# Re-splitting the batch into 256, 256, 512, 512, 512 wide tiles, with a deeper gather ring and smaller transpose staging buffers

A Trainium2 kernel in raw Bass, reviewed for correctness before it was run.

## The reference

~~~python
import numpy as np
import jax
import jax.numpy as jnp
def _softmax(x, axis=-1):
    return jax.nn.softmax(x, axis=axis)
def _gelu(x):
    return jax.nn.gelu(x, approximate=True)
def _silu(x):
    return jax.nn.silu(x)
def _sigmoid(x):
    return jax.nn.sigmoid(x)
def _layernorm(x, axis=-1, eps=1e-05):
    m = jnp.mean(x, axis=axis, keepdims=True)
    v = jnp.var(x, axis=axis, keepdims=True)
    return (x - m) / jnp.sqrt(v + eps)
def _scatter_add(tgt, idx, src, axis=0):
    return tgt.at[idx].add(src)
def _segment_sum(src, seg, n):
    return jax.ops.segment_sum(src, seg, n)
kernel_name = 'mk_dlrm_tower_d1_rec_r8_a5f555'
def setup_inputs(seed: int=0):
    np.random.seed(seed)
    _w = jnp.asarray
    def _rec_inputs():
        import jax
        import jax.numpy as jnp
        _tk = jax.random.key(seed)
        dense_ctx = jax.random.normal(jax.random.fold_in(_tk, 190), (2048, 16), jnp.float32)
        ids = jnp.stack([jax.random.randint(jax.random.fold_in(_tk, 200 + f), (2048,), 0, v, jnp.int32) for f, v in enumerate([1000, 125000, 1250, 12500, 12500, 1250, 1000, 1000, 12500, 12500, 125000, 12500, 125000, 12500, 1250, 1000, 1250, 1250, 12500, 1000, 12500, 1000, 1000, 1000, 1000, 1000, 1250, 1250, 1000, 1000, 1000, 1000])], axis=1)
        tbl_0 = 0.05 * jax.random.normal(jax.random.fold_in(_tk, 500 + 0), (1000, 64), jnp.float32)
        tbl_1 = 0.05 * jax.random.normal(jax.random.fold_in(_tk, 500 + 1), (125000, 64), jnp.float32)
        tbl_2 = 0.05 * jax.random.normal(jax.random.fold_in(_tk, 500 + 2), (1250, 64), jnp.float32)
        tbl_3 = 0.05 * jax.random.normal(jax.random.fold_in(_tk, 500 + 3), (12500, 64), jnp.float32)
        tbl_4 = 0.05 * jax.random.normal(jax.random.fold_in(_tk, 500 + 4), (12500, 64), jnp.float32)
        tbl_5 = 0.05 * jax.random.normal(jax.random.fold_in(_tk, 500 + 5), (1250, 64), jnp.float32)
        tbl_6 = 0.05 * jax.random.normal(jax.random.fold_in(_tk, 500 + 6), (1000, 64), jnp.float32)
        tbl_7 = 0.05 * jax.random.normal(jax.random.fold_in(_tk, 500 + 7), (1000, 64), jnp.float32)
        tbl_8 = 0.05 * jax.random.normal(jax.random.fold_in(_tk, 500 + 8), (12500, 64), jnp.float32)
        tbl_9 = 0.05 * jax.random.normal(jax.random.fold_in(_tk, 500 + 9), (12500, 64), jnp.float32)
        tbl_10 = 0.05 * jax.random.normal(jax.random.fold_in(_tk, 500 + 10), (125000, 64), jnp.float32)
        tbl_11 = 0.05 * jax.random.normal(jax.random.fold_in(_tk, 500 + 11), (12500, 64), jnp.float32)
        tbl_12 = 0.05 * jax.random.normal(jax.random.fold_in(_tk, 500 + 12), (125000, 64), jnp.float32)
        tbl_13 = 0.05 * jax.random.normal(jax.random.fold_in(_tk, 500 + 13), (12500, 64), jnp.float32)
        tbl_14 = 0.05 * jax.random.normal(jax.random.fold_in(_tk, 500 + 14), (1250, 64), jnp.float32)
        tbl_15 = 0.05 * jax.random.normal(jax.random.fold_in(_tk, 500 + 15), (1000, 64), jnp.float32)
        tbl_16 = 0.05 * jax.random.normal(jax.random.fold_in(_tk, 500 + 16), (1250, 64), jnp.float32)
        tbl_17 = 0.05 * jax.random.normal(jax.random.fold_in(_tk, 500 + 17), (1250, 64), jnp.float32)
        tbl_18 = 0.05 * jax.random.normal(jax.random.fold_in(_tk, 500 + 18), (12500, 64), jnp.float32)
        tbl_19 = 0.05 * jax.random.normal(jax.random.fold_in(_tk, 500 + 19), (1000, 64), jnp.float32)
        tbl_20 = 0.05 * jax.random.normal(jax.random.fold_in(_tk, 500 + 20), (12500, 64), jnp.float32)
        tbl_21 = 0.05 * jax.random.normal(jax.random.fold_in(_tk, 500 + 21), (1000, 64), jnp.float32)
        tbl_22 = 0.05 * jax.random.normal(jax.random.fold_in(_tk, 500 + 22), (1000, 64), jnp.float32)
        tbl_23 = 0.05 * jax.random.normal(jax.random.fold_in(_tk, 500 + 23), (1000, 64), jnp.float32)
        tbl_24 = 0.05 * jax.random.normal(jax.random.fold_in(_tk, 500 + 24), (1000, 64), jnp.float32)
        tbl_25 = 0.05 * jax.random.normal(jax.random.fold_in(_tk, 500 + 25), (1000, 64), jnp.float32)
        tbl_26 = 0.05 * jax.random.normal(jax.random.fold_in(_tk, 500 + 26), (1250, 64), jnp.float32)
        tbl_27 = 0.05 * jax.random.normal(jax.random.fold_in(_tk, 500 + 27), (1250, 64), jnp.float32)
        tbl_28 = 0.05 * jax.random.normal(jax.random.fold_in(_tk, 500 + 28), (1000, 64), jnp.float32)
        tbl_29 = 0.05 * jax.random.normal(jax.random.fold_in(_tk, 500 + 29), (1000, 64), jnp.float32)
        tbl_30 = 0.05 * jax.random.normal(jax.random.fold_in(_tk, 500 + 30), (1000, 64), jnp.float32)
        tbl_31 = 0.05 * jax.random.normal(jax.random.fold_in(_tk, 500 + 31), (1000, 64), jnp.float32)
        _rk = jax.random.fold_in(_tk, 7)
        W_top1 = 0.0428746 * jax.random.normal(jax.random.fold_in(_tk, 801), (544, 512), jnp.float32)
        W_top2 = 0.0441942 * jax.random.normal(jax.random.fold_in(_tk, 802), (512, 256), jnp.float32)
        W_top3 = 0.0625 * jax.random.normal(jax.random.fold_in(_tk, 803), (256, 1), jnp.float32)
        b_top1 = jnp.zeros((512,), jnp.float32)
        b_top2 = jnp.zeros((256,), jnp.float32)
        return (dense_ctx, ids, tbl_0, tbl_1, tbl_2, tbl_3, tbl_4, tbl_5, tbl_6, tbl_7, tbl_8, tbl_9, tbl_10, tbl_11, tbl_12, tbl_13, tbl_14, tbl_15, tbl_16, tbl_17, tbl_18, tbl_19, tbl_20, tbl_21, tbl_22, tbl_23, tbl_24, tbl_25, tbl_26, tbl_27, tbl_28, tbl_29, tbl_30, tbl_31, W_top1, b_top1, W_top2, b_top2, W_top3)
    dense_ctx, ids, tbl_0, tbl_1, tbl_2, tbl_3, tbl_4, tbl_5, tbl_6, tbl_7, tbl_8, tbl_9, tbl_10, tbl_11, tbl_12, tbl_13, tbl_14, tbl_15, tbl_16, tbl_17, tbl_18, tbl_19, tbl_20, tbl_21, tbl_22, tbl_23, tbl_24, tbl_25, tbl_26, tbl_27, tbl_28, tbl_29, tbl_30, tbl_31, W_top1, b_top1, W_top2, b_top2, W_top3 = _rec_inputs()
    def _L0_rec_setup():
        import jax, jax.numpy as jnp
        import numpy as np
        B, F, D = (512, 32, 64)
        II, JJ = np.triu_indices(F, k=1)
        P = II.shape[0]
        key = jax.random.key(seed)
        kx, kk = jax.random.split(key)
        x = jax.random.normal(kx, (B, F, D), dtype=jnp.float32)
        kernels = jax.random.normal(kk, (P, D, D), dtype=jnp.float32) * 0.001
        return {'x': x, 'kernels': kernels}
    _L0_rec_all = _L0_rec_setup()
    _L0_rec_in = {k: v for k, v in _L0_rec_all.items() if k in ('kernels',)}
    del _L0_rec_all
    return {'dense_ctx': dense_ctx, 'ids': ids, 'tbl_0': tbl_0, 'tbl_1': tbl_1, 'tbl_2': tbl_2, 'tbl_3': tbl_3, 'tbl_4': tbl_4, 'tbl_5': tbl_5, 'tbl_6': tbl_6, 'tbl_7': tbl_7, 'tbl_8': tbl_8, 'tbl_9': tbl_9, 'tbl_10': tbl_10, 'tbl_11': tbl_11, 'tbl_12': tbl_12, 'tbl_13': tbl_13, 'tbl_14': tbl_14, 'tbl_15': tbl_15, 'tbl_16': tbl_16, 'tbl_17': tbl_17, 'tbl_18': tbl_18, 'tbl_19': tbl_19, 'tbl_20': tbl_20, 'tbl_21': tbl_21, 'tbl_22': tbl_22, 'tbl_23': tbl_23, 'tbl_24': tbl_24, 'tbl_25': tbl_25, 'tbl_26': tbl_26, 'tbl_27': tbl_27, 'tbl_28': tbl_28, 'tbl_29': tbl_29, 'tbl_30': tbl_30, 'tbl_31': tbl_31, 'W_top1': W_top1, 'b_top1': b_top1, 'W_top2': W_top2, 'b_top2': b_top2, 'W_top3': W_top3, 'L0_rec_kernels': _L0_rec_in['kernels']}
def reference(dense_ctx, ids, tbl_0, tbl_1, tbl_2, tbl_3, tbl_4, tbl_5, tbl_6, tbl_7, tbl_8, tbl_9, tbl_10, tbl_11, tbl_12, tbl_13, tbl_14, tbl_15, tbl_16, tbl_17, tbl_18, tbl_19, tbl_20, tbl_21, tbl_22, tbl_23, tbl_24, tbl_25, tbl_26, tbl_27, tbl_28, tbl_29, tbl_30, tbl_31, W_top1, b_top1, W_top2, b_top2, W_top3, L0_rec_kernels):
    import jax
    import jax.numpy as jnp
    def _L0_rec_ref(x, kernels):
        import jax, jax.numpy as jnp
        import numpy as np
        B, F, D = (512, 32, 64)
        II, JJ = np.triu_indices(F, k=1)
        P = II.shape[0]
        z = jnp.sum(x, axis=-1)
        xi = x[:, II, :]
        xj = x[:, JJ, :]
        outer = jnp.einsum('bpd,pde,bpe->bp', xi, kernels, xj)
        return jnp.concatenate([z, outer], axis=1)
    e = jnp.stack([tbl_0[ids[:, 0]], tbl_1[ids[:, 1]], tbl_2[ids[:, 2]], tbl_3[ids[:, 3]], tbl_4[ids[:, 4]], tbl_5[ids[:, 5]], tbl_6[ids[:, 6]], tbl_7[ids[:, 7]], tbl_8[ids[:, 8]], tbl_9[ids[:, 9]], tbl_10[ids[:, 10]], tbl_11[ids[:, 11]], tbl_12[ids[:, 12]], tbl_13[ids[:, 13]], tbl_14[ids[:, 14]], tbl_15[ids[:, 15]], tbl_16[ids[:, 16]], tbl_17[ids[:, 17]], tbl_18[ids[:, 18]], tbl_19[ids[:, 19]], tbl_20[ids[:, 20]], tbl_21[ids[:, 21]], tbl_22[ids[:, 22]], tbl_23[ids[:, 23]], tbl_24[ids[:, 24]], tbl_25[ids[:, 25]], tbl_26[ids[:, 26]], tbl_27[ids[:, 27]], tbl_28[ids[:, 28]], tbl_29[ids[:, 29]], tbl_30[ids[:, 30]], tbl_31[ids[:, 31]]], axis=1)
    z = _L0_rec_ref(e, L0_rec_kernels)
    z = z.reshape(z.shape[0], -1)
    h = jnp.concatenate([z, dense_ctx], axis=1)
    h = jnp.maximum(h @ W_top1 + b_top1, 0.0)
    h = jnp.maximum(h @ W_top2 + b_top2, 0.0)
    y = h @ W_top3
    return y
_drawn_inputs = setup_inputs
def setup_inputs(seed=0):
    import zlib
    import numpy as np
    out = dict(_drawn_inputs(seed))
    spreads = {'b_top1': (0.0, 0.1), 'b_top2': (0.0, 0.1)}
    factors = {'L0_rec_kernels': 64.0}
    for name, (base, spread) in spreads.items():
        noise = np.random.default_rng([zlib.crc32(name.encode()), seed]).standard_normal(out[name].shape)
        drawn = base * np.exp(spread * noise) if base else spread * noise
        out[name] = jnp.asarray(drawn.astype(out[name].dtype))
    for name, factor in factors.items():
        out[name] = (out[name] * factor).astype(out[name].dtype)
    return out
~~~

## The kernel before

This version passed the check below.

~~~python
import concourse.bass as bass
from concourse import mybir
from contextlib import ExitStack
P = 128
BATCH, FIELDS, DIM = 2048, 32, 64
DENSE = 16
N1, N2 = 512, 256
COUPLES = FIELDS // 2
TILE = 512
WIDTHS = [128, 384, 512, 512, 512]
TILES = len(WIDTHS)
GATHER_SLOTS = 7
XT_SLOTS = 18
HALF_SLOTS = 2
FIRST_EXTRA = XT_SLOTS
EXTRAS = 4
Y_SLOTS = 3
GROUP_SLOTS = [4] * TILES
PROD_SLOTS = 8
SPLIT_WIDTH = 256
SETS = COUPLES // 4
QUADRANTS = 4
STRIPS = 32
J1, J2 = N1 // P, N2 // P
K_CHUNKS = [2, 4, 8, 8, 8, 8, 8, 8, 8, 8, 8, 8, 8, 8, 8, 8, 6]
def steps_of_tile():
    steps = []
    for k in range(COUPLES):
        if k == COUPLES - 1:
            steps += [("inner", SETS - 1, n) for n in range(3)]
        steps += [("pair", k, m) for m in range(k - k % 2)]
        if k % 4 == 0 and k:
            steps += [("inner", k // 4 - 1, n) for n in range(3)]
    return steps
def inner_units(s, n):
    a, b, c, d, e, f, g, h = range(8 * s, 8 * s + 8)
    return [((a, (c, d)), (h, (e, f))),
            ((c, (b, d)), (f, (e, g))),
            ((g, (e, h)), (b, (a, d)))][n]
def units_of(step):
    kind, k, m = step
    if kind == "pair":
        return (2 * k, (2 * m, 2 * m + 1)), (2 * k + 1, (2 * m, 2 * m + 1))
    return inner_units(k, m)
STEPS = steps_of_tile()
N_STEPS = len(STEPS)
UNITS = 2 * N_STEPS
CHUNK_STEPS = 2 * STRIPS
CHUNKS = -(-N_STEPS // CHUNK_STEPS)
PAIRS = FIELDS * (FIELDS - 1) // 2
assert sum(WIDTHS) == BATCH and 4 * UNITS // 2 >= PAIRS and sum(K_CHUNKS) == N_STEPS
def step_at(*step):
    return STEPS.index(step)
def k_chunk(d):
    c = 0
    while d >= sum(K_CHUNKS[:c + 1]):
        c += 1
    return c
def pack(t):
    return TILE // WIDTHS[t]
def step_columns(t):
    return 32 if WIDTHS[t] >= SPLIT_WIDTH else P
def groups(t):
    size = GROUP_SLOTS[t] * pack(t)
    return list(range(0, N_STEPS, size)) + [N_STEPS]
def group_number(t, d):
    return sum(len(groups(before)) - 1 for before in range(t)) + d // (GROUP_SLOTS[t] * pack(t))
def ends_chunk(t, g):
    end = groups(t)[g + 1]
    return end == N_STEPS or end % CHUNK_STEPS == 0
assert all(P % pack(t) == 0 and N_STEPS % pack(t) == 0 and CHUNK_STEPS % (GROUP_SLOTS[t] * pack(t)) == 0
           for t in range(TILES))
def unit_place(u):
    r = u % (QUADRANTS * STRIPS)
    return r % QUADRANTS, r // QUADRANTS
def last_step_of_couple(k):
    out = 0
    for d, (kind, a, b) in enumerate(STEPS):
        if kind == "pair" and k in (a, b) or kind == "inner" and a == k // 4:
            out = d
    return out
def first_step_of_couple(k):
    return min(d for d, (kind, a, _) in enumerate(STEPS) if kind == "pair" and a >= k)
def rowsets(t):
    return WIDTHS[t] // P
def first_block(t):
    return sum(WIDTHS[:t]) // P
JOIN_MARGIN = 3
JOIN_SPACING = 2.5
JOIN_LEAD = 5
FIRST_SPLITS = [(0, 100), (0, 104), (0, 110), (0, 116), (1, 1), (1, 4), (1, 9), (1, 14), (1, 20)]
FIRST_JOINS = [(0, 108), (0, 112), (0, 120), (0, 123), (1, 4), (1, 8), (1, 13), (1, 18), (1, 24)]
def full_steps(t, d):
    return (N_STEPS * sum(WIDTHS[:t]) + d * WIDTHS[t]) / TILE
def join_at(t, k):
    if t == 1 and k < len(FIRST_JOINS):
        return full_steps(*FIRST_JOINS[k])
    d = first_step_of_couple(k) if k < COUPLES - 1 else step_at("inner", SETS - 1, 0) - 6
    at = full_steps(t, d) - JOIN_MARGIN
    return at if k == COUPLES - 1 else min(at, join_at(t, k + 1) - JOIN_SPACING)
def split_at(t, k):
    if t == 1 and k < len(FIRST_SPLITS):
        return full_steps(*FIRST_SPLITS[k])
    return join_at(t, k) - JOIN_LEAD
def moves_of(t):
    moves = {d: [] for d in range(N_STEPS)}
    events = [(at(u, k), what, u, k) for u in range(1, TILES) for k in range(COUPLES)
              for what, at in (("split", split_at), ("join", join_at))]
    for at, what, u, k in sorted(events):
        if full_steps(t, 0) <= at < full_steps(t, N_STEPS):
            moves[int((at - full_steps(t, 0)) * TILE / WIDTHS[t] + 1e-6)].append((what, u, k))
    return moves
def mlp_steps(t):
    return (4, 4, 8, 12) if t == 1 else (4, 12, 20, 28)
def first_tile_work():
    work = {d: [] for d in range(N_STEPS)}
    p = pack(0)
    for k in range(COUPLES):
        d = first_step_of_couple(k)
        d = d if k <= 8 else d - 3 if k < COUPLES - 1 else step_at("inner", SETS - 1, 0) - 9
        work[d // p * p].append(("couple", 0, k))
    for s, d in enumerate((first_step_of_couple(4), step_at("inner", 1, 0) - 6, step_at("inner", 2, 0) - 8,
                           step_at("inner", SETS - 1, 0) - 7)):
        work[d // p * p].append(("extra", 0, s))
    work[108].append(("fields", 0, 0))
    return work
def later_tile_work(t):
    work = {d: [] for d in range(N_STEPS)}
    for d, what in zip(mlp_steps(t), (("mlp1", t - 1, 0), ("mlp1", t - 1, 1), ("mlp2", t - 1, 0), ("mlp3", t - 1, 0))):
        work[d].append(what)
    work[108].append(("fields", t, 0))
    work[0].append(("extra", t, 0))
    for n in range(1, SETS):
        joined = int((join_at(t, 4 * n + 3) - full_steps(t, 0)) * TILE / WIDTHS[t])
        work[max(step_at("inner", n - 1, 2) + 10, joined + 1)].append(("extra", t, n))
    return work
def plan(t):
    work = first_tile_work() if t == 0 else later_tile_work(t)
    moves = moves_of(t)
    order = []
    for d in range(N_STEPS):
        order += work[d] + moves[d]
        order.append(("step", t, d))
        if d + 1 in groups(t):
            g = groups(t).index(d + 1) - 1
            if g > 0:
                order.append(("sum", t, g - 1))
            elif t > 0:
                order.append(("sum", t - 1, len(groups(t - 1)) - 2))
    if t == TILES - 1:
        order.append(("sum", t, len(groups(t)) - 2))
        order += [("mlp1", t, 0), ("mlp1", t, 1), ("mlp2", t, 0), ("mlp3", t, 0)]
    return order
PLAN = [what for t in range(TILES) for what in plan(t)]
Y_ORDER = [what for what in PLAN if what[0] in ("couple", "fields", "mlp1", "mlp2", "mlp3")
           or what[0] == "step" and what[2] % pack(what[1]) == 0]
Y_USES = {what: u for u, what in enumerate(Y_ORDER)}
def runs_of(t):
    runs, d = [], 0
    while d < N_STEPS:
        (kind, k, m), n = STEPS[d], 1
        if d % pack(t) < pack(t) - 1 and kind == "pair" and STEPS[d + 1] == ("pair", k, m + 1):
            n = 1 + (slot_of(t, m + 1) == slot_of(t, m) + 1)
        runs.append((d, n))
        d += n
    return runs
def y_use(kind, t, n):
    return Y_USES[(kind, t, n // pack(t) * pack(t) if kind == "step" else n)]
def move_number(t, k):
    return COUPLES * (t - 1) + k
def act_uses_through(u):
    return sum(what[0] != "step" for what in Y_ORDER[:u + 1])
GATHER_LEAD = 48
FULL_STEPS = [0]
for _t in range(TILES):
    for _d in range(N_STEPS):
        FULL_STEPS.append(FULL_STEPS[-1] + WIDTHS[_t] / TILE)
def steps_before_gather(t, k, i):
    goal = split_at(t, k) - GATHER_LEAD + i
    return sum(done <= goal for done in FULL_STEPS) - 1 if goal > 0 else 0
def slot_of(t, k):
    return (COUPLES * t + k) % XT_SLOTS
def slots_of(t, step):
    kind, k, m = step
    if kind == "pair":
        return slot_of(t, m), slot_of(t, m)
    return [(slot_of(t, 4 * k + 1), slot_of(t, 4 * k + 2)),
            (FIRST_EXTRA, FIRST_EXTRA + 2), (FIRST_EXTRA + 1, FIRST_EXTRA + 3)][m]
def tower_program(nc, dense, ids, tables, pair_k, w1, w1z, b1, w2, b2, w3, out):
    f32, i32, u16 = mybir.dt.float32, mybir.dt.int32, mybir.dt.uint16
    ACT = mybir.ActivationFunctionType
    ALU = mybir.AluOpType
    with ExitStack() as ctx:
        def sb(name, shape, dt=f32):
            return ctx.enter_context(nc.sbuf_tensor(name, shape, dt))
        def bank(name, shape):
            return ctx.enter_context(nc.psum_tensor(name, shape, f32))
        def sem(name):
            return ctx.enter_context(nc.semaphore(name))
        kw = sb("kw", [P, N_STEPS, P])
        xt = sb("xt", [P, XT_SLOTS + EXTRAS, TILE])
        prod = sb("prod", [P, PROD_SLOTS, 2 * TILE])
        rows = sb("rows", [P, GATHER_SLOTS, TILE // P, 2, DIM])
        h_in = sb("h_in", [P, CHUNKS, 2, TILE])
        split = sb("split", [P, HALF_SLOTS, 4 * TILE // P, P], u16)
        halves = sb("halves", [P, HALF_SLOTS, 4 * TILE // P, P], u16)
        z_rows = sb("z_rows", [P, 2, TILE // P, 2, DIM])
        z_in = sb("z_in", [P, TILE])
        h1 = sb("h1", [P, J1, TILE])
        h2 = h1[:, 0:J2, :]
        w1_sb = sb("w1_sb", [P, CHUNKS, 2, N1])
        w1z_sb = sb("w1z_sb", [P, N1])
        w2_sb = sb("w2_sb", [P, J1, N2])
        w3_sb = sb("w3_sb", [P, J2])
        b1_sb = sb("b1_sb", [P, J1])
        b2_sb = sb("b2_sb", [P, J2])
        ids_sb = sb("ids_sb", [P, BATCH // P, FIELDS], i32)
        ident = sb("ident", [P, P])
        ones_strip = sb("ones_strip", [P, 63])
        y_banks = [bank(f"y{i}", [P, 2, TILE]) for i in range(Y_SLOTS)]
        accs = bank("accs", [P, 2, TILE])
        first_ids_loaded = sem("first_ids_loaded")
        ids_loaded = sem("ids_loaded")
        ident_zeroed = sem("ident_zeroed")
        strip_zeroed = sem("strip_zeroed")
        consts_made = sem("consts_made")
        z_rows_zeroed = sem("z_rows_zeroed")
        k_loaded = [sem(f"k_loaded{c}") for c in range(len(K_CHUNKS))]
        gathered = [sem(f"gathered{s}") for s in range(GATHER_SLOTS)]
        extra_made = sem("extra_made")
        y_full = sem("y_full")
        y_read = sem("y_read")
        act_read = sem("act_read")
        half_read = sem("half_read")
        summed = sem("summed")
        acc_read = sem("acc_read")
        fields_summed = sem("fields_summed")
        fields_doubled = sem("fields_doubled")
        dense_loaded = [sem(f"dense_loaded{i}") for i in range(2)]
        rows_split = sem("rows_split")
        transposed = sem("transposed")
        joined = sem("joined")
        small_loaded = sem("small_loaded")
        weights_loaded = sem("weights_loaded")
        out_stored = sem("out_stored")
        block = ctx.enter_context(nc.Block())
        def y_part(t, d, n=1):
            u, w, i = y_use("step", t, d), WIDTHS[t], d % pack(t)
            y = y_banks[u % Y_SLOTS][:, :, i * w:(i + n) * w]
            return y if n == 1 else y.rearrange("p h (s b) -> p s h b", s=n)
        def prod_part(t, d, n=1):
            w, i = WIDTHS[t], d % (GROUP_SLOTS[t] * pack(t))
            slot = PROD_SLOTS // 2 * (group_number(t, d) % 2) + i // pack(t)
            first = i % pack(t) * 2 * w
            part = prod[:, slot, first:first + 2 * n * w]
            return part.rearrange("p (h b) -> p h b", h=2) if n == 1 else part.rearrange("p (s h b) -> p s h b", s=n, h=2)
        def couple(t, k):
            return COUPLES * t + k
        def rows_in(n):
            return sum(16 * 2 * rowsets(m // COUPLES) for m in range(n % GATHER_SLOTS, n + 1, GATHER_SLOTS))
        @block.gpsimd
        def _(pool):
            pool.memset(ident[:], 0.0).then_inc(ident_zeroed, 1)
            pool.wait_ge(ident_zeroed, 1)
            pool.affine_select(out=ident[:], in_=ident[:], compare_op=ALU.not_equal, fill=1.0, base=0,
                               pattern=[[-1, P]], channel_multiplier=1).then_inc(consts_made, 1)
            pool.wait_ge(first_ids_loaded, 16)
            for t in range(TILES):
                if t == 1:
                    pool.wait_ge(ids_loaded, 16)
                for k in range(COUPLES):
                    n = couple(t, k)
                    s = n % GATHER_SLOTS
                    if n >= GATHER_SLOTS:
                        before, kb = divmod(n - GATHER_SLOTS, COUPLES)
                        if before == 0:
                            pool.wait_ge(y_full, y_use("couple", 0, kb) + 1)
                        else:
                            pool.wait_ge(rows_split, move_number(before, kb) + 1)
                        pool.wait_ge(fields_summed, n - GATHER_SLOTS + 1)
                    for h in range(2):
                        for c in range(rowsets(t)):
                            f = 2 * k + h
                            b = first_block(t) + c
                            steps = steps_before_gather(t, k, rowsets(t) * h + c) if t > 0 else 0
                            if steps > 0:
                                pool.wait_ge(y_read, steps)
                            pool.indirect_dma_start(
                                out=rows[:, s, c, h, :], out_offset=None, in_=tables[f],
                                in_offset=bass.IndirectOffsetOnAxis(ap=ids_sb[:, b, f:f + 1], axis=0)
                            ).then_inc(gathered[s], 16)
            for n in range(COUPLES * TILES - GATHER_SLOTS, COUPLES * TILES):
                pool.wait_ge(gathered[n % GATHER_SLOTS], rows_in(n))
        @block.sync
        def _(sp):
            sp.dma_start(ids_sb[:, 0:rowsets(0), :], ids[:, 0:rowsets(0), :]).then_inc(first_ids_loaded, 16)
            sp.dma_start(ids_sb[:, rowsets(0):, :], ids[:, rowsets(0):, :]).then_inc(ids_loaded, 16)
            first = 0
            for c, n in enumerate(K_CHUNKS):
                sp.dma_start(kw[:, first:first + n, :],
                             pair_k[:, first * P:(first + n) * P].rearrange("p (k e) -> p k e", e=P)
                             ).then_inc(k_loaded[c], 16)
                first += n
            sp.dma_start(b1_sb[:], b1).then_inc(small_loaded, 16)
            sp.dma_start(b2_sb[:], b2).then_inc(small_loaded, 16)
            sp.dma_start(w3_sb[:], w3).then_inc(small_loaded, 16)
            sp.dma_start(w1_sb[:], w1).then_inc(weights_loaded, 16)
            sp.dma_start(w1z_sb[:], w1z).then_inc(weights_loaded, 16)
            sp.dma_start(w2_sb[:], w2).then_inc(weights_loaded, 16)
            for t in range(1, TILES):
                for k in range(COUPLES):
                    i = move_number(t, k)
                    slot, r = i % HALF_SLOTS, 2 * rowsets(t)
                    sp.wait_ge(rows_split, i + 1)
                    if i >= 1:
                        sp.wait_ge(transposed, 16 * i)
                    if i >= HALF_SLOTS:
                        sp.wait_ge(joined, i - HALF_SLOTS + 1)
                    sp.dma_start_transpose(halves[:, slot, 0:r, :],
                                           split[:, slot, 0:r, :].rearrange("p c d -> p (c d)")
                                           ).then_inc(transposed, 16)
            sp.wait_ge(transposed, 16 * COUPLES * (TILES - 1))
        @block.scalar
        def _(act):
            def load_dense(t):
                for half in range(2):
                    act.dma_start(z_rows[:, t % 2, 0:rowsets(t), half, FIELDS:FIELDS + DENSE],
                                  dense[:, first_block(t):first_block(t) + rowsets(t), :]
                                  ).then_inc(dense_loaded[t % 2], 16)
            def copy_couple(k):
                u = y_use("couple", 0, k)
                w = WIDTHS[0]
                act.wait_ge(y_full, u + 1)
                nc.scalar.copy(xt[:, slot_of(0, k), 0:w], y_banks[u % Y_SLOTS][:, 0, 0:w]).then_inc(act_read, 1)
            def split_rows(t, k):
                n, i, r = couple(t, k), move_number(t, k), 2 * rowsets(t)
                words = rows[:, n % GATHER_SLOTS, 0:rowsets(t), :, :].rearrange("p c h d -> p (c h d)").bitcast(u16)
                act.wait_ge(gathered[n % GATHER_SLOTS], rows_in(n))
                if i >= HALF_SLOTS:
                    act.wait_ge(transposed, 16 * (i - HALF_SLOTS + 1))
                nc.scalar.copy(split[:, i % HALF_SLOTS, 0:r, :].rearrange("p (s c) d -> p s (c d)", s=2),
                               words.rearrange("p (n s) -> p s n", s=2)).then_inc(rows_split, 1)
            def join_halves(t, k):
                n, i, r, w = couple(t, k), move_number(t, k), 2 * rowsets(t), WIDTHS[t]
                act.wait_ge(transposed, 16 * (i + 1))
                if n >= XT_SLOTS:
                    before, kb = divmod(n - XT_SLOTS, COUPLES)
                    act.wait_ge(y_read, N_STEPS * before + last_step_of_couple(kb) + 1)
                nc.scalar.copy(xt[:, slot_of(t, k), 0:w].bitcast(u16).rearrange("p (n s) -> p s n", s=2),
                               halves[:, i % HALF_SLOTS, 0:r, :].rearrange("p (s c) d -> p s (c d)", s=2)
                               ).then_inc(joined, 1)
            def make_extra(t, s):
                b, d, e = [slot_of(t, 4 * s + n) for n in range(3)]
                g = slot_of(t, 4 * s + 3)
                if t == 0:
                    act.wait_ge(act_read, act_uses_through(y_use("couple", 0, 4 * s + 3)))
                else:
                    act.wait_ge(joined, move_number(t, 4 * s + 3) + 1)
                if s > 0:
                    act.wait_ge(y_read, N_STEPS * t + step_at("inner", s - 1, 2) + 1)
                elif t > 0:
                    act.wait_ge(y_read, N_STEPS * (t - 1) + step_at("inner", SETS - 1, 2) + 1)
                x0, x1, x2, x3 = range(FIRST_EXTRA, FIRST_EXTRA + EXTRAS)
                w = WIDTHS[t]
                nc.scalar.copy(xt[0:DIM, x0, 0:w], xt[DIM:P, b, 0:w]).then_inc(extra_made, 1)
                nc.scalar.copy(xt[0:DIM, x3, 0:w], xt[0:DIM, b, 0:w]).then_inc(extra_made, 1)
                nc.scalar.copy(xt[DIM:P, x0:x3 + 1:3, 0:w], xt[DIM:P, d:d + 1, 0:w].to_broadcast([DIM, 2, w])
                               ).then_inc(extra_made, 1)
                nc.scalar.copy(xt[0:DIM, x1:x2 + 1, 0:w], xt[0:DIM, e:e + 1, 0:w].to_broadcast([DIM, 2, w])
                               ).then_inc(extra_made, 1)
                nc.scalar.copy(xt[DIM:P, x2, 0:w], xt[0:DIM, g, 0:w]).then_inc(extra_made, 1)
                nc.scalar.copy(xt[DIM:P, x1, 0:w], xt[DIM:P, g, 0:w]).then_inc(extra_made, 1)
            def read_acc(t, c):
                act.wait_ge(summed, group_number(t, min(CHUNK_STEPS * (c + 1), N_STEPS) - 1) + 1)
                if t > 0:
                    act.wait_ge(y_full, y_use("mlp1", t - 1, 1) + 1)
                w = WIDTHS[t]
                nc.scalar.copy(h_in[:, c, :, 0:w], accs[:, :, 0:w]).then_inc(acc_read, 1)
            def read_fields(t):
                u = y_use("fields", t, 0)
                w = WIDTHS[t]
                act.wait_ge(y_full, u + 1)
                if t + 2 < TILES:
                    load_dense(t + 2)
                nc.scalar.copy(z_in[:, 0:w], y_banks[u % Y_SLOTS][:, 0, 0:w]).then_inc(act_read, 1)
            def read_mlp1(t, pair):
                u = y_use("mlp1", t, pair)
                w = WIDTHS[t]
                if t == 0 and pair == 0:
                    act.wait_ge(small_loaded, 48)
                elif pair == 0:
                    act.wait_ge(y_full, y_use("mlp2", t - 1, 0) + 1)
                    act.wait_ge(out_stored, 16 * t)
                act.wait_ge(y_full, u + 1)
                for h, done in enumerate((half_read, act_read)):
                    j = 2 * pair + h
                    nc.scalar.activation(h1[:, j, 0:w], y_banks[u % Y_SLOTS][:, h, 0:w], ACT.Relu,
                                         bias=b1_sb[:, j:j + 1]).then_inc(done, 1)
            def read_mlp2(t):
                u = y_use("mlp2", t, 0)
                w = WIDTHS[t]
                if t > 0:
                    act.wait_ge(y_full, y_use("mlp3", t - 1, 0) + 1)
                act.wait_ge(y_full, u + 1)
                for j, done in enumerate((half_read, act_read)):
                    nc.scalar.activation(h2[:, j, 0:w], y_banks[u % Y_SLOTS][:, j, 0:w], ACT.Relu,
                                         bias=b2_sb[:, j:j + 1]).then_inc(done, 1)
            def read_mlp3(t):
                u = y_use("mlp3", t, 0)
                w = WIDTHS[t]
                act.wait_ge(y_full, u + 1)
                nc.scalar.copy(h1[0:1, 0, 0:w], y_banks[u % Y_SLOTS][0:1, 0, 0:w]).then_inc(act_read, 1)
                act.wait_ge(act_read, act_uses_through(u))
                act.dma_start(out[0:1, P * first_block(t):P * first_block(t) + w], h1[0:1, 0, 0:w]
                              ).then_inc(out_stored, 16)
            act.wait_ge(z_rows_zeroed, 1)
            for t in range(2):
                load_dense(t)
            for what, t, n in PLAN:
                if what == "couple":
                    copy_couple(n)
                elif what == "split":
                    split_rows(t, n)
                elif what == "join":
                    join_halves(t, n)
                elif what == "extra":
                    make_extra(t, n)
                elif what == "sum" and ends_chunk(t, n):
                    read_acc(t, groups(t)[n] // CHUNK_STEPS)
                elif what == "fields":
                    read_fields(t)
                elif what == "mlp1":
                    read_mlp1(t, n)
                elif what == "mlp2":
                    read_mlp2(t)
                elif what == "mlp3":
                    read_mlp3(t)
            act.wait_ge(out_stored, 16 * TILES)
        @block.vector
        def _(dve):
            dve.memset(ones_strip[:], 0.0).then_inc(strip_zeroed, 1)
            dve.memset(z_rows[:], 0.0).then_inc(z_rows_zeroed, 1)
            dve.wait_ge(strip_zeroed, 1)
            dve.memset(ones_strip[:, STRIPS - 1:STRIPS], 1.0).then_inc(consts_made, 1)
            dve.wait_ge(z_rows_zeroed, 1)
            def field_sums(t, k):
                n = couple(t, k)
                dve.wait_ge(gathered[n % GATHER_SLOTS], rows_in(n))
                if k == 0 and t > 1:
                    dve.wait_ge(y_full, y_use("fields", t - 2, 0) + 1)
                nc.vector.reduce_sum(z_rows[:, t % 2, 0:rowsets(t), 0, 2 * k:2 * k + 2],
                                     rows[:, n % GATHER_SLOTS, 0:rowsets(t), :, :], axis=mybir.AxisListType.X
                                     ).then_inc(fields_summed, 1)
                if k == COUPLES - 1:
                    dve.wait_ge(fields_summed, n + 1)
                    nc.vector.tensor_copy(z_rows[:, t % 2, 0:rowsets(t), 1, 0:FIELDS],
                                          z_rows[:, t % 2, 0:rowsets(t), 0, 0:FIELDS]).then_inc(fields_doubled, 1)
            def multiply(t, d, n):
                g = group_number(t, d)
                w = WIDTHS[t]
                if d % pack(t) == 0:
                    dve.wait_ge(y_full, y_use("step", t, d) + 1)
                if g >= 2 and d in groups(t):
                    dve.wait_ge(summed, g - 1)
                if STEPS[d][0] == "inner" and STEPS[d][2] > 0:
                    dve.wait_ge(extra_made, 6 * (SETS * t + STEPS[d][1] + 1))
                m0, m1 = slots_of(t, STEPS[d])
                if n == 2:
                    x = xt[:, m0:m0 + 2, 0:w].rearrange("p s (h b) -> p s h b", h=1).to_broadcast([P, 2, 2, w])
                elif m0 == m1:
                    x = xt[:, m0:m0 + 1, 0:w].to_broadcast([P, 2, w])
                elif m0 < m1:
                    x = xt[:, m0:m1 + 1:m1 - m0, 0:w]
                else:
                    x = xt[:, m1:m0 + 1:m0 - m1, 0:w][:, ::-1, :]
                nc.vector.tensor_tensor(prod_part(t, d, n), y_part(t, d, n), x, ALU.mult).then_inc(y_read, n)
            runs = [dict(runs_of(t)) for t in range(TILES)]
            for what, t, n in PLAN:
                if what in ("couple", "split"):
                    field_sums(t, n)
                elif what == "step" and n in runs[t]:
                    multiply(t, n, runs[t][n])
        @block.tensor
        def _(pe):
            def take_y(u):
                if u >= Y_SLOTS:
                    kind, t, d = Y_ORDER[u - Y_SLOTS]
                    if kind == "step":
                        pe.wait_ge(y_read, N_STEPS * t + d + pack(t))
                    else:
                        pe.wait_ge(act_read, act_uses_through(u - Y_SLOTS))
                return y_banks[u % Y_SLOTS]
            def transpose_couple(k):
                slot = k % GATHER_SLOTS
                pe.wait_ge(gathered[slot], rows_in(k))
                y = take_y(y_use("couple", 0, k))
                for c in range(rowsets(0)):
                    last = nc.tensor.transpose(y[:, 0, P * c:P * c + P],
                                               rows[:, slot, c, :, :].rearrange("p h d -> p (h d)"), ident[:])
                last.then_inc(y_full, 1)
            def do_step(t, d):
                units = units_of(STEPS[d])
                k = max(units[0][0], units[1][0]) // 2
                if t == 0:
                    pe.wait_ge(act_read, act_uses_through(y_use("couple", 0, k)))
                else:
                    pe.wait_ge(joined, move_number(t, k) + 1)
                if t == 0 and (d == 0 or k_chunk(d) != k_chunk(d - 1)):
                    pe.wait_ge(k_loaded[k_chunk(d)], 16)
                if d % pack(t) == 0:
                    take_y(y_use("step", t, d))
                y = y_part(t, d)
                w = WIDTHS[t]
                size = step_columns(t)
                for first in range(0, P, size):
                    columns = slice(first, first + size)
                    for h in range(2):
                        part = slice(DIM * h, DIM * h + DIM)
                        last = nc.tensor.matmul(y[columns, h, :], kw[part, d, columns],
                                                xt[part, slot_of(t, units[h][0] // 2), 0:w], start=True, stop=True)
                if d % pack(t) == pack(t) - 1:
                    last.then_inc(y_full, 1)
            def sum_group(t, g):
                first, end = groups(t)[g:g + 2]
                c = CHUNKS * t + first // CHUNK_STEPS
                w = WIDTHS[t]
                if first % CHUNK_STEPS == 0 and c >= 1:
                    pe.wait_ge(acc_read, c)
                pe.wait_ge(y_read, N_STEPS * t + end)
                for u in range(2 * first, 2 * end):
                    q, s = unit_place(u)
                    for n in range(2):
                        part = slice(DIM * n, DIM * n + DIM)
                        last = nc.tensor.matmul(accs[32 * q:32 * q + 32, n, 0:w],
                                                ones_strip[part, STRIPS - 1 - s:2 * STRIPS - 1 - s],
                                                prod_part(t, u // 2)[part, u % 2, :], start=s == 0,
                                                stop=ends_chunk(t, g) and u >= 2 * end - QUADRANTS)
                last.then_inc(summed, 1)
            def transpose_fields(t):
                pe.wait_ge(fields_doubled, t + 1)
                pe.wait_ge(dense_loaded[t % 2], 32 * (t // 2 + 1))
                y = take_y(y_use("fields", t, 0))
                for c in range(rowsets(t)):
                    last = nc.tensor.transpose(y[:, 0, P * c:P * c + P],
                                               z_rows[:, t % 2, c, :, :].rearrange("p h d -> p (h d)"), ident[:])
                last.then_inc(y_full, 1)
            def mlp1(t, pair):
                if pair == 0:
                    if t == 0:
                        pe.wait_ge(weights_loaded, 48)
                    pe.wait_ge(act_read, act_uses_through(y_use("fields", t, 0)))
                    pe.wait_ge(acc_read, CHUNKS * (t + 1) - 1)
                w = WIDTHS[t]
                y = take_y(y_use("mlp1", t, pair))
                for h in range(2):
                    j = 2 * pair + h
                    for c in range(CHUNKS - 1):
                        for n in range(2):
                            nc.tensor.matmul(y[:, h, 0:w], w1_sb[:, c, n, j * P:(j + 1) * P], h_in[:, c, n, 0:w],
                                             start=c == 0 and n == 0, stop=False)
                for h in range(2):
                    part = slice(DIM * h, DIM * h + DIM)
                    j = 2 * pair + h
                    nc.tensor.matmul(y[:, h, 0:w], w1z_sb[part, j * P:(j + 1) * P], z_in[part, 0:w],
                                     start=False, stop=False)
                pe.wait_ge(acc_read, CHUNKS * (t + 1))
                for h in range(2):
                    j = 2 * pair + h
                    for n in range(2):
                        last = nc.tensor.matmul(y[:, h, 0:w], w1_sb[:, CHUNKS - 1, n, j * P:(j + 1) * P],
                                                h_in[:, CHUNKS - 1, n, 0:w], start=False, stop=n == 1)
                last.then_inc(y_full, 1)
            def mlp2(t):
                u = y_use("mlp2", t, 0)
                w = WIDTHS[t]
                for c in range(J1):
                    if c % 2 == 0:
                        pe.wait_ge(half_read, 3 * t + c // 2 + 1)
                    else:
                        pe.wait_ge(act_read, act_uses_through(y_use("mlp1", t, c // 2)))
                    if c == 0:
                        y = take_y(u)
                    for j in range(J2):
                        last = nc.tensor.matmul(y[:, j, 0:w], w2_sb[:, c, j * P:(j + 1) * P], h1[:, c, 0:w],
                                                start=c == 0, stop=c == J1 - 1)
                last.then_inc(y_full, 1)
            def mlp3(t):
                pe.wait_ge(half_read, 3 * t + 3)
                y = take_y(y_use("mlp3", t, 0))
                w = WIDTHS[t]
                for c in range(J2):
                    if c == J2 - 1:
                        pe.wait_ge(act_read, act_uses_through(y_use("mlp2", t, 0)))
                    last = nc.tensor.matmul(y[0:1, 0, 0:w], w3_sb[:, c:c + 1], h2[:, c, 0:w],
                                            start=c == 0, stop=c == J2 - 1)
                last.then_inc(y_full, 1)
            pe.wait_ge(consts_made, 2)
            for what, t, n in PLAN:
                if what == "couple":
                    transpose_couple(n)
                elif what == "step":
                    do_step(t, n)
                elif what == "sum":
                    sum_group(t, n)
                elif what == "fields":
                    transpose_fields(t)
                elif what == "mlp1":
                    mlp1(t, n)
                elif what == "mlp2":
                    mlp2(t)
                elif what == "mlp3":
                    mlp3(t)
def kernel(**inputs):
    import numpy as np
    import concourse.bacc as bacc
    from concourse.bass_utils import run_bass_kernel_spmd
    f32 = mybir.dt.float32
    nc = bacc.Bacc("TRN2", target_bir_lowering=False, num_devices=1)
    arrays = {}
    def dram_in(name, a):
        a = np.ascontiguousarray(a)
        arrays[name] = a
        return nc.dram_tensor(name, a.shape, mybir.dt.from_np(a.dtype), kind="ExternalInput").ap()
    ids = np.asarray(inputs["ids"]).reshape(BATCH // P, P, FIELDS).transpose(1, 0, 2)
    dense = np.asarray(inputs["dense_ctx"]).reshape(BATCH // P, P, DENSE).transpose(1, 0, 2)
    index = {}
    for i in range(FIELDS):
        for j in range(i + 1, FIELDS):
            index[(i, j)] = len(index)
    pair_k = np.asarray(inputs["L0_rec_kernels"])
    w_top1 = np.asarray(inputs["W_top1"])
    k = np.zeros((P, N_STEPS, P), pair_k.dtype)
    w1 = np.zeros((CHUNKS, 2, P, N1), w_top1.dtype)
    for d, step in enumerate(STEPS):
        for h, (i, targets) in enumerate(units_of(step)):
            u = 2 * d + h
            q, s = unit_place(u)
            for n, f in enumerate(targets):
                pair = index[(min(i, f), max(i, f))]
                k[DIM * h:DIM * h + DIM, d, DIM * n:DIM * n + DIM] = pair_k[pair] if i < f else pair_k[pair].T
                w1[u // (QUADRANTS * STRIPS), n, 32 * q + s] = w_top1[FIELDS + pair]
    w1z = np.zeros((P, N1), w_top1.dtype)
    for half in (0, DIM):
        w1z[half:half + FIELDS] = w_top1[:FIELDS]
        w1z[half + FIELDS:half + FIELDS + DENSE] = w_top1[FIELDS + PAIRS:]
    args = [
        dram_in("dense", dense),
        dram_in("ids", ids),
        [dram_in(f"tbl_{f}", np.asarray(inputs[f"tbl_{f}"])) for f in range(FIELDS)],
        dram_in("pair_k", k.reshape(P, N_STEPS * P)),
        dram_in("w1", w1.transpose(2, 0, 1, 3)),
        dram_in("w1z", w1z),
        dram_in("b1", np.asarray(inputs["b_top1"]).reshape(J1, P).T),
        dram_in("w2", np.asarray(inputs["W_top2"]).reshape(J1, P, N2).transpose(1, 0, 2)),
        dram_in("b2", np.asarray(inputs["b_top2"]).reshape(J2, P).T),
        dram_in("w3", np.asarray(inputs["W_top3"]).reshape(J2, P).T),
        nc.dram_tensor("out", (1, BATCH), f32, kind="ExternalOutput").ap(),
    ]
    tower_program(nc, *args)
    r = run_bass_kernel_spmd(nc, [arrays], core_ids=[0])
    return r.results[0]["out"].reshape(BATCH, 1)
~~~

## The change

The first two batch tiles become equally wide at 256 rows, so that both run two steps per PSUM slot and both use the column-split matmuls. The `split` and `halves` staging buffers shrink to the size actually used, and part of the space freed pays for an eighth gather slot. The hand-placed splits and joins of tile 1 are cut to the first few couples, with the general formula placing the rest. The MLP of the first tile now follows the same step positions as that of the later tiles.

~~~diff
--- before.py
+++ after.py
@@ -6,11 +6,11 @@
 DENSE = 16
 N1, N2 = 512, 256
 COUPLES = FIELDS // 2
 TILE = 512
-WIDTHS = [128, 384, 512, 512, 512]
+WIDTHS = [256, 256, 512, 512, 512]
 TILES = len(WIDTHS)
-GATHER_SLOTS = 7
+GATHER_SLOTS = 8
 XT_SLOTS = 18
 HALF_SLOTS = 2
 FIRST_EXTRA = XT_SLOTS
 EXTRAS = 4
@@ -87,10 +87,10 @@
     return sum(WIDTHS[:t]) // P
 JOIN_MARGIN = 3
 JOIN_SPACING = 2.5
 JOIN_LEAD = 5
-FIRST_SPLITS = [(0, 100), (0, 104), (0, 110), (0, 116), (1, 1), (1, 4), (1, 9), (1, 14), (1, 20)]
-FIRST_JOINS = [(0, 108), (0, 112), (0, 120), (0, 123), (1, 4), (1, 8), (1, 13), (1, 18), (1, 24)]
+FIRST_SPLITS = [(0, 98), (0, 101)]
+FIRST_JOINS = [(0, 106)]
 def full_steps(t, d):
     return (N_STEPS * sum(WIDTHS[:t]) + d * WIDTHS[t]) / TILE
 def join_at(t, k):
     if t == 1 and k < len(FIRST_JOINS):
@@ -110,9 +110,9 @@
         if full_steps(t, 0) <= at < full_steps(t, N_STEPS):
             moves[int((at - full_steps(t, 0)) * TILE / WIDTHS[t] + 1e-6)].append((what, u, k))
     return moves
 def mlp_steps(t):
-    return (4, 4, 8, 12) if t == 1 else (4, 12, 20, 28)
+    return 4, 12, 20, 28
 def first_tile_work():
     work = {d: [] for d in range(N_STEPS)}
     p = pack(0)
     for k in range(COUPLES):
@@ -201,10 +201,10 @@
         xt = sb("xt", [P, XT_SLOTS + EXTRAS, TILE])
         prod = sb("prod", [P, PROD_SLOTS, 2 * TILE])
         rows = sb("rows", [P, GATHER_SLOTS, TILE // P, 2, DIM])
         h_in = sb("h_in", [P, CHUNKS, 2, TILE])
-        split = sb("split", [P, HALF_SLOTS, 4 * TILE // P, P], u16)
-        halves = sb("halves", [P, HALF_SLOTS, 4 * TILE // P, P], u16)
+        split = sb("split", [P, HALF_SLOTS, 2 * TILE // P, P], u16)
+        halves = sb("halves", [P, HALF_SLOTS, 2 * TILE // P, P], u16)
         z_rows = sb("z_rows", [P, 2, TILE // P, 2, DIM])
         z_in = sb("z_in", [P, TILE])
         h1 = sb("h1", [P, J1, TILE])
         h2 = h1[:, 0:J2, :]
~~~

## The check

The check is the build for the chip, then a run in the instruction-level simulator with its race detector on. The run must end, and the outputs must be finite and agree with the reference within bounds. The ways it can end:

A. it passes
B. a data race: two accesses to the same memory (SBUF, PSUM or DRAM) that nothing orders, a PSUM bank conflict among them
C. a semaphore race: a wait that different increments can meet, or an increment or clear that is not ordered with a wait and can change what the wait sees
D. deadlock or hang: instructions wait on each other for ever, whether the build finds the cycle, the simulator stops, or the run times out
E. NaN or inf turns up in an output or on the way
F. wrong values: finite, but they differ from the reference by more than the check allows
G. a read of memory that was never written or still holds another tile's data, or an access out of bounds
H. the build refuses the kernel: no space, an operand or instruction that the hardware rules do not allow, or a check of the builder such as low-precision accumulation
I. the chip stops the program with an error

## The review, before the run

**Space and shapes.** `r = 2 * rowsets(t)` is at most 8, so `2 * TILE // P` = 8 rows in `split` and `halves` is exact. `rows` grows to 16 KiB per partition. All SBUF tensors sum to about 205,600 bytes per partition, below the roughly 208 KiB that the Trainium skill's SBUF page leaves usable. The asserts hold: `pack` is 2 for tiles 0 and 1, 124 % 2 = 0 and 64 % 8 = 0.

**Y ring.** `y_full` counts uses in order, so no other use may fall inside a pack. Tile 0 rounds its couple uses with `d // p * p` and has its fields use at step 108, and tile 1 uses steps 4, 12, 20, 28 and 108, all even. Safe.

**Gather ring.** Slot reuse waits on `fields_summed` and on either `y_full` or `rows_split` for `n - GATHER_SLOTS`. `rows_in` strides by the same constant. Gather 16 needs couple 8 (step 26) and at most 8 steps read, long before split (1,0) at step 98. Safe.

**Splits and joins of tile 1.**
- Joins 0 to 4 fall at tile 0 steps 106, 107, 112, 117 and 122.
- Join 2 overwrites slot 0 and waits for `y_read` ≥ 111. Steps 110 and 111 precede it in the plan.
- Split i needs transpose i-2, which needs join i-4, and that join always comes earlier.
- Every later join precedes the first step of its couple (join 5 at step 4 against 11, join 15 at 95 against 107).

**Extras.** Tile 1 makes them at steps 0, 20, 51 and 96. Each follows its joins and the last read of the previous set, and each precedes its inner steps. Safe.

**Products and runs.** A pair run starts only at an even step and is 1024 columns wide, which fills one `prod` slot. The wrap from slot 17 to 0 gives `n = 1`. The two `h` halves of a step lie in different PSUM banks, as before. Safe.

**Last sum of a tile against the next tile's MLP.** This is the least trustworthy place. `plan(t)` defers the last group of tile t-1 to the end of group 0 of tile t:

`elif t > 0: order.append(("sum", t - 1, len(groups(t - 1)) - 2))`

The group size is `GROUP_SLOTS[t] * pack(t)`. Tile 1 used to be 384 wide, with pack 1 and groups of 4. The deferred sum then came after step 3, and `("mlp1", 0, 0)` came before step 4, in the right order. Now tile 1 has pack 2 and groups of 8, so `("sum", 0, 15)` comes after step 7. `mlp_steps(1)` still begins at 4, so PE's order is steps 0–3, `mlp1(0, 0)`, steps 4–7, `sum_group(0, 15)`.

In `mlp1(0, 0)` the first wait, `acc_read` ≥ 1, is met by the chunk that ends at step 64. The second is `pe.wait_ge(acc_read, CHUNKS * (t + 1))`, which is 2. The only second increment of `acc_read` is `read_acc(0, 1)` on ACT. It waits for `summed` ≥ 16, and that increment is the `last.then_inc(summed, 1)` of `sum_group(0, 15)`, behind the blocked instruction in PE's own stream.

ACT is stuck as well: `read_mlp1(0, 0)` precedes `read_acc(0, 1)` in its order and waits for the `y_full` that PE never sends. DVE finishes the packs of steps 0–3 and then waits for step 4. Nothing else increments `acc_read` or `summed`, so the cycle is closed on every run.

Tiles 2 to 4 keep groups of 4, so their deferred sum after step 3 still precedes `mlp1` at 4. Only tile 1 is broken, and starting its MLP at step 8 or later would restore the order.

**Numerics.** Arithmetic and weight layout are unchanged, and no unordered access was found before the stall.

Chances: A 2, B 2, C 1, D 92, E 0, F 1, G 1, H 1, I 0.

Forecast: D

## The result

The version deadlocked.

~~~text
DeadlockException: Deadlock detected!
simulate(): machine quiescent with 23 timeline(s) still parked — deadlock:
  core 0 I-2249: parked on SemWait { wait: SyncWait { sync_type: semaphore, id: 142, ant_name: Some("rows_split"), wait_mode: sem_ge_imm, wait_value: Some(8), wait_reg: None }, receive_overhead_ns: 0 }
  core 0 I-2594: parked on SemWait { wait: SyncWait { sync_type: semaphore, id: 132, ant_name: Some("y_full"), wait_mode: sem_ge_imm, wait_value: Some(82), wait_reg: None }, receive_overhead_ns: 8 }
  core 0 I-2595: parked on DeviceAcquire { device: Engine { engine: Activation, component: WAIT_STAGE }, role: OTHER, parts: DeviceParts { mask: 65535, mode: 0 } }
  core 0 I-2597: parked on DeviceAcquire { device: Engine { engine: Activation, component: WAIT_STAGE }, role: OTHER, parts: DeviceParts { mask: 65535, mode: 0 } }
  core 0 I-3395: parked on SemWait { wait: SyncWait { sync_type: semaphore, id: 132, ant_name: Some("y_full"), wait_mode: sem_ge_imm, wait_value: Some(83), wait_reg: None }, receive_overhead_ns: 11 }
  core 0 I-539: parked on SemWait { wait: SyncWait { sync_type: semaphore, id: 142, ant_name: Some("rows_split"), wait_mode: sem_ge_imm, wait_value: Some(8), wait_reg: None }, receive_overhead_ns: 8 }
  core 0 I-6351: parked on DeviceAcquire { device: Engine { engine: PE, component: WAIT_STAGE }, role: OTHER, parts: DeviceParts { mask: 65535, mode: 0 } }
  core 0 I-6351: parked on SemWait { wait: SyncWait { sync_type: semaphore, id: 137, ant_name: Some("acc_read"), wait_mode: sem_ge_imm, wait_value: Some(2), wait_reg: None }, receive_overhead_ns: 29 }
  core 0 I-6352: parked on DeviceAcquire { device: Engine { engine: PE, component: WAIT_STAGE }, role: OTHER, parts: DeviceParts { mask: 65535, mode: 0 } }
  core 0 I-6353: parked on DeviceAcquire { device: Engine { engine: PE, component: WAIT_STAGE }, role: OTHER, parts: DeviceParts { mask: 65535, mode: 0 } }
  core 0 I-6354: parked on DeviceAcquire { device: Engine { engine: PE, component: WAIT_STAGE }, role: OTHER, parts: DeviceParts { mask: 65535, mode: 0 } }
  core 0 I-6356: parked on DeviceAcquire { device: Engine { engine: PE, component: WAIT_STAGE }, role: OTHER, parts: DeviceParts { mask: 65535, mode: 0 } }
  Core 0: PE waits for ACT, ACT waits for PE.
  Core 0: PE is stuck at I-6351 (Matmult, kernel.py:570): acc_read (Sem137) is 1 and must be >= 2. ACT I-2603 (TensorCopy, kernel.py:378) would add 1, but comes 6 instructions after I-2594, where ACT is stuck; 8 more instructions would add to it.
[cut]
~~~

## Why

**The fault.** Two step positions inside tile 1 are set independently, and the new `WIDTHS` reverses their order. One is the first entry of `mlp_steps`, which is 4. The other is the position of the previous tile's deferred last sum:

`order.append(("sum", t - 1, len(groups(t - 1)) - 2))`

That sum is placed after the first group of tile t, whose length is `GROUP_SLOTS[t] * pack(t)`.

- **Before the change**, tile 1 was 384 wide, so `pack(1)` was 1 and its groups held 4 steps. The deferred sum followed step 3, and `("mlp1", 0, 0)` came just before step 4.
- **After it**, tile 1 is 256 wide, so `pack(1)` is 2 and its groups hold 8 steps. The deferred sum follows step 7, while `("mlp1", 0, 0)` still comes before step 4.

**PE in code order.** Steps 0–3 of tile 1 come first, then `mlp1(0, 0)`, then steps 4–7, then `sum_group(0, 15)`. The holder, `sum_group(0, 15)`, therefore stands behind the waiter, `mlp1(0, 0)`. In the latter, `pe.wait_ge(acc_read, CHUNKS * (t + 1))` asks for 2, since 124 steps make `CHUNKS` 2.

**ACT in code order.** `read_mlp1(0, 0)` comes first and `read_acc(0, 1)` later, after the moves of steps 4 and 5. Only `read_acc(0, 1)` brings `acc_read` from 1 to 2. It needs `summed` ≥ 16, which only `sum_group(0, 15)` supplies.

So PE waits for an ACT copy. That copy stands behind an ACT instruction which waits for the `y_full` that the blocked `mlp1` would give. The copy also needs a PE sum that stands behind the same `mlp1`.

**The numbers agree.**
- Tile 0 makes 16 couple uses, 62 packs and one fields use of the Y banks, 79 in all. Two packs of tile 1 make 81, so `mlp1(0, 0)` is the 82nd. ACT is parked on `y_full` ≥ 82 at I-2594.
- The pack of step 4 is the 83rd, which is the I-3395 wait and matches `multiply` on DVE.
- The tool puts PE at "acc_read (Sem137) is 1 and must be >= 2". It names ACT I-2603 as the next increment, "6 instructions after I-2594".
- The "8 more instructions" fit ten `acc_read` increments, two per tile.
- The two waits for `rows_split` ≥ 8 are consequences. Split (1, 7) is computed to tile 1 step 5, behind the ACT stall, and both SP and Pool wait for it.

**Repair (not run).** No repair is shown. A small one is to start the MLP in tile 1 after its first group, for example `return (8, 12, 20, 28) if t == 1 else (4, 12, 20, 28)`. Position 8 is even, so it does not split a pack. The sum after step 7 and `read_acc(0, 1)` then precede `mlp1(0, 0)` in both streams. By the code this removes the cycle, because `sum_group(0, 15)` on PE and `read_acc(0, 1)` on ACT then no longer stand behind the blocked instructions.

Restoring the old `mlp_steps` line would not help, since its first entry for tile 1 is also 4. `GATHER_SLOTS`, the smaller `split` and `halves`, and the new `FIRST_SPLITS` and `FIRST_JOINS` take no part in the cycle. Tiles 2 to 4 keep groups of 4 and are in order.

**Not settled.** The message is cut, and the run ends early in tile 1. Whether the rest of the kernel would be free of races and give right values is not shown.

## On a chip

By the code the chip would hang too: the cycle lies in the fixed instruction order of PE and ACT and does not depend on timing. The Trainium skill's page "TensorE: Matmul & The Clock Gate" says matmuls keep program order, and "Debugging Trainium Hangs" names an unsatisfiable set of semaphore waits as a cause of a hang. No chip run is shown.

## The review in hindsight

The review was right in cause and in letter. The deciding step was recomputing the group size from the new width: "Now tile 1 has pack 2 and groups of 8, so `("sum", 0, 15)` comes after step 7." It then set that beside the unchanged 4 in `mlp_steps` and wrote out the PE order.

It also checked the other side of the loop. It saw that `read_mlp1(0, 0)` precedes `read_acc(0, 1)` on ACT, and that only `sum_group(0, 15)` can raise `summed` to 16. The tool's `acc_read` of 1 against 2, and its ACT stop ahead of the copy that would add 1, confirm the blocked wait and the order on ACT; `summed` does not appear in the printed part of the message.

It stated DVE's stopping point too, at step 4, and the parked wait for `y_full` ≥ 83 agrees. The SP and Pool waits on `rows_split` were not predicted, but they only follow from the ACT stall. No real flaw in the argument is visible.

## What to carry to other kernels

When a tile width or packing factor changes, recompute every position in the schedule that derives from it, and compare each with positions written as plain numbers. For work deferred into the next tile, list each engine's order around the deferral and check that, wherever a wait depends on an instruction of its own stream, directly or through another engine, that instruction stands before the wait. A hand-written step number that was just late enough before can become too early without being edited.
